# A change to a kernel

A Trainium2 kernel in raw Bass. Each change is traced through the code before it is run; then its result is given, and at the end why.

## The inputs

From the reference program:

~~~python
kernel_name = 'mk_metaformer_d1_conv_nchw256_r2_3c3033'
~~~

The reference program's inputs, by name, type and shape:

~~~text
x: float32 [1, 128, 40, 40]
L0_conv_w_qkv: float32 [384, 128]
L0_conv_b_qkv: float32 [384]
L0_conv_w_proj: float32 [128, 128]
L0_conv_b_proj: float32 [128]
L0_ffn_router_w: float32 [8, 128]
L0_ffn_w1: float32 [8, 128, 128]
L0_ffn_b1: float32 [8, 128]
L0_ffn_w2: float32 [8, 128, 128]
L0_ffn_b2: float32 [8, 128]
~~~

## The kernel

This version passes the check below. Parts that the changes do not touch are left out, as marked.

~~~python
from contextlib import ExitStack
import numpy as np
import concourse.bass as bass
from concourse import mybir
F32 = mybir.dt.float32
I32 = mybir.dt.int32
ALU = mybir.AluOpType
ACT = mybir.ActivationFunctionType
AX = mybir.AxisListType.X
C = 128
HEADS = 8
HC = C // HEADS
SZ = 40
L = SZ * SZ
K = 17
PAD = K // 2
K2 = K * K
PS = SZ + 2 * PAD
IMG = 3168
IMGP = PS + IMG
SLAB = (PS + 1) * K
NU = 9
FRONT, REAR = C - 1 - K, C - 1
GAP = REAR + FRONT
ZBUF = GAP + C * SLAB
NZK, NZV = 4, 4
SKEW = 1079
BIG = 1e30
Q = 400
NQ = L // Q
NB = 3
NC3 = 3 * C + K
KTW = NU * C + K
GW = 26
YP = SZ + 2 * 8 - 1
KH = SZ + 8
BOFF = 135
BW = 334
TKW = 216
NCC = HC - 1
GIMG = (SZ - 1) * PS + SZ + NCC
TW = 32
NTW = C // TW
TS = TW // HC
NPS = TS + 1
PW, PL = 34, 8
PN = PL + PW * SZ + 4
NR = 23
E8 = 8
TT = 100
NT = L // TT
def lanes():
    s = C - 1 - np.arange(C)
    co = 97 * s % C
    assert ((K2 * co) % C == s).all()
    return s, co, K2 * co // C
# ... lines 57 to 80 left out
    hot = (hs[:, None] == np.arange(8)[None]) & (r[:, None] != 0)
# ... lines 82 to 92 left out
    off, at, parts = 0, {}, []
    for n, a in t.items():
        a = np.asarray(a, np.float32).reshape(C, -1)
        at[n] = (off, a.shape[1])
        off += a.shape[1]
        parts.append(a)
    return at, np.ascontiguousarray(np.concatenate(parts, 1))
CAT, CTAB = consts()
def touched_tile(u, i):
    top = 8 * u + TS * i + NPS - 2
    ys = [y for y in range(SZ) if 8 * u + TS * i - GW <= y + y // HC <= top]
    return (ys[0], ys[-1] + 1) if ys else None
def blocks(x, t):
    pos = []
    for k in range(4 * t, 4 * t + 4):
        for h in range(8):
            if 0 <= k - h < SZ:
                pos += [K * k - h + x, K * k - h + x + HC - 1]
    return [d for d in (0, 1) if min(pos) // C <= t // 2 + d <= max(pos) // C]
def turns(x):
    olds = [x - 2, x - 1] if x >= 2 else [x - 1]
    if len(olds) == 2 and olds[0] // K == olds[1] // K:
        return [("turn2", olds[0] % K, olds[0] // K)]
    return [("turn1", o % K, o // K) for o in olds]
def program(nc, x_in, wq_t, wqr_t, wk_t, wv_t, wp_t, bq_rot, bq_s, bkv, bproj, rw_t, w1, b1_t, w2, b2, ctab, out):
    with ExitStack() as ctx:
        def sb(name, cols, dt=F32):
            return ctx.enter_context(nc.sbuf_tensor(name, [C, cols], dt))
        def sem(name):
            return ctx.enter_context(nc.semaphore(name))
        def dram(name, n):
            return nc.dram_tensor(name, [n], F32, kind="Internal")
        def v(t, off, *dims, parts=C, p0=0):
            pitch = t[:].ap[0][0]
            return bass.AP(t[:].tensor, t[:].offset + p0 * pitch + off, [[pitch, parts]] + [list(d) for d in dims])
        def dv(t, off, *dims):
            return bass.AP(t[:].tensor, off, [list(d) for d in dims])
        con = sb("con", CTAB.shape[1])
        def cv(name, *dims, off=0, parts=C):
            o, n = CAT[name]
            return v(con, o + off, *(dims or [(1, n)]), parts=parts)
        kimg, vimg = sb("kimg", IMGP), sb("vimg", IMGP)
        xt, xln = sb("xt", L), sb("xln", L)
        qrot, sbd, ebd = sb("qrot", SZ * YP), sb("sbd", SZ * YP), sb("ebd", L)
        wide = sb("wide", 2 * L)
        frot = wide[:, 0:L]
        tok = frot
        lg = wide[:, L:2 * L]
        qy = ebd
        den, rt = sb("den", SZ * NB), sb("rt", SZ * NB)
        uv = [sb(f"uv{i}", SLAB) for i in range(2)]
        sk = [sb(f"sk{i}", NU * C) for i in range(2)]
        zt = sb("zt", 3 * NU * C)
        slabs = sb("slabs", 2 * NU * C + 2 * KTW + 4 * 8 * KH + 2 * 8 * KH)
        sv = [slabs[:, i * NU * C:(i + 1) * NU * C] for i in range(2)]
        a0 = 2 * NU * C
        kt = [slabs[:, a0 + i * KTW:a0 + (i + 1) * KTW] for i in range(2)]
        a0 += 2 * KTW
        wb = [slabs[:, a0 + i * 8 * KH:a0 + (i + 1) * 8 * KH] for i in range(4)]
        a0 += 4 * 8 * KH
        inj = [slabs[:, a0 + i * 8 * KH:a0 + (i + 1) * 8 * KH] for i in range(2)]
        scn, exb = sb("scn", 2 * NB * NC3), sb("exb", 2 * NB * NC3)
        ex = [exb[:, i * NB * NC3:(i + 1) * NB * NC3] for i in range(2)]
        lowest = sb("lowest", 2 * NB)
        pm = [sb(f"pm{i}", PN) for i in range(2)]
        mx = [sb(f"mx{i}", 4 * SZ) for i in range(2)]
        hotp = [sb(f"hotp{i}", 8 * SZ) for i in range(2)]
        osel = sb("osel", NPS * SZ)
        pr = [sb(f"pr{i}", L) for i in range(2)]
        wq2, wqr, wk, wv, wp = sb("wq2", 2 * C), sb("wqr", C), sb("wk", C), sb("wv", C), sb("wp", C)
        qspread = [sv, kt]
        prod = [pr[0], pr[1], ebd, pr[1]]
        gk, gk_own = wide, scn
        gv, gv_own = zt, kimg
        rexp = zt
        bqr, bqs, bk2, bp = sb("bqr", SZ), sb("bqs", HC), sb("bk2", 2), sb("bp", 1)
        rw, b1s, b2s = sb("rw", E8), sb("b1s", E8), sb("b2s", C)
        w1s, w2s = sk
        mean_w = sb("mean_w", C)
        epst = sb("epst", 2)
        stat = sb("stat", 2 * NT)
        hb = [v((kimg, vimg)[e // 4], e % 4 * Q, (1, Q)) for e in range(E8)]
        hw = [v(scn, i * Q, (1, Q)) for i in range(2)]
        combt = sbd
        ps = ctx.enter_context(nc.psum_tensor("ps", [C, 8 * 512], F32))
        def bank(b, *dims, off=0, parts=C, p0=0):
            return v(ps, 512 * b + off, *dims, parts=parts, p0=p0)
        kimd, vimd = dram("kimd", (C + 2 * HC) * IMGP), dram("vimd", (C + 2 * HC) * IMGP)
        zsl = dram("zsl", (NZK + NZV) * ZBUF + GAP)
        frd = dram("frd", 2 * C * L)
        combd = dram("combd", E8 * L)
        names = """x_in w_q w_kv w_late consts const_set zero_img zero_buf gaps_in
            mean_ready centred sq_ready var_ready std_ready rstd_ready rstd_spread normed
            k_ready v_ready k_copied v_copied qt_ready qt_copied q_spread
            bq_scaled qy_ready qy_copied qr_ready qr_copied
            kim_out kim_in vim_out vim_in gk_ready gv_ready
            zslab zt_ready zt_copied
            pq_ready kprod kpair kacc sb_copied
            slab_copied w_ready inj_ready kt_half kt_turned scores_done shifted exps pt_done mask_ready masked
            hot eb_red av_done o_used fd_ready
            eb_perm vprod vacc rot_out nat_in zsum rden rexp_ready r_nat att_nat proj_done
            resid logit_ready route comb_ready comb_t comb_copied
            h_ready comb_out c_ready gelu_done weighted y_done y_evac y_sum out_sent""".split()
        S = {n: sem(n) for n in names}
        zstored = [sem(f"zstored{i}") for i in range(2)]
        zskewed = [sem(f"zskewed{i}") for i in range(2)]
        stored = [sem(f"stored{i}") for i in range(2)]
        skewv = [sem(f"skewv{i}") for i in range(2)]
        weights_in = [sem(f"weights_in{k}") for k in range(1, NQ)]
        block = ctx.enter_context(nc.Block())
        ZORDER = (1, 2, 3, 0)
        RROWS = ((0, 16, 0), (9, 32, 16), (25, 40, 39))
        ROT = []
        for y in range(SZ):
            if not ROT or K * y // C != K * ROT[-1][0] // C:
                ROT.append([y, y])
            ROT[-1][1] = y + 1
        def zt_bank(n, g):
            return (4, 4, 0, 3)[n] + g if n < 3 else (3, 0, 1)[g]
        def zrow(b):
            return b * ZBUF + GAP
        def store_slab(eng, b, src, done):
            eng.dma_start(dv(zsl, zrow(b), (SLAB, C), (1, SLAB)), src[:]).then_inc(done, 16)
        def load_skewed(eng, b, dst, off, done):
            eng.dma_start(v(dst, off, (1, SKEW)),
                          dv(zsl, zrow(b) - FRONT, (SLAB + 1, C), (1, SKEW))).then_inc(done, 16)
        def images_out(eng, img, d, done):
            eng.dma_start(dv(d, 0, (IMGP, C), (1, IMGP)), img[:]).then_inc(done, 16)
            eng.dma_start(dv(d, C * IMGP, (IMGP, 2 * HC), (1, IMGP)), v(img, 0, (1, IMGP), parts=2 * HC)).then_inc(done, 16)
        def images_in(eng, d, before, own, done):
            n = 8 * NCC
            eng.dma_start(v(before, 0, (1, GIMG), parts=n),
                          dv(d, (2 * HC + 1) * IMGP + 17 * PS + K + 1 - HC, (IMGP + 1, NCC), (HC * IMGP, 8), (1, GIMG))
                          ).then_inc(done, 16)
            eng.dma_start(v(own, 0, (1, GIMG), parts=n),
                          dv(d, K + 1 - HC, (IMGP + 1, NCC), (HC * IMGP, 8), (1, GIMG))).then_inc(done, 16)
        def live(cc):
            return 8 * (NCC - cc)
        def weight_slab(j, e):
            return v(slabs, 2 * Q * e + Q * j, (1, Q))
        def weight_last(e):
            return v((qrot, ebd)[e // 4], e % 4 * Q, (1, Q))
        def lgv(i, *dims):
            return v(lg, i * NT * 8, *(dims or [(8, NT), (1, 8)]), parts=TT)
        mm = nc.tensor.matmul
        NROUTE = 26
        @block.sync
        def _(sp):
            sp.wait_ge(S["const_set"], 4)
            for k in range(NQ):
                sp.dma_start(xt[:, k * Q:(k + 1) * Q], x_in[:, k * Q:(k + 1) * Q]).then_inc(S["x_in"], 16)
            sp.dma_start(wk[:], wk_t).then_inc(S["w_kv"], 16)
            sp.dma_start(wv[:], wv_t).then_inc(S["w_kv"], 16)
            sp.dma_start(bk2[:], bkv).then_inc(S["w_kv"], 16)
            sp.dma_start(bp[:], bproj).then_inc(S["w_late"], 16)
            sp.dma_start(wp[:], wp_t).then_inc(S["w_late"], 16)
            sp.dma_start(rw[:], rw_t).then_inc(S["w_late"], 16)
            sp.dma_start(b1s[:], b1_t).then_inc(S["w_late"], 16)
            sp.dma_start(b2s[0:E8, :], b2).then_inc(S["w_late"], 16)
            sp.wait_ge(S["zero_buf"], 1)
            n = NZK + NZV + 1
# ... lines 254 to 256 left out
            def zk_store(n):
                sp.wait_ge(S["zslab"], n + 1)
                store_slab(sp, ZORDER[n], uv[n & 1], zstored[n & 1])
            def zk_load(n):
                sp.wait_ge(zstored[n & 1], 16 * (n // 2 + 1))
                if n >= 2:
                    sp.wait_ge(S["zt_ready"], 3 * (n - 1))
                load_skewed(sp, ZORDER[n], sk[n & 1], K * ZORDER[n], zskewed[n & 1])
            sp.wait_ge(S["zero_buf"], 4)
            sp.wait_ge(S["gaps_in"], 16)
            sp.wait_ge(S["kim_out"], 32)
            sp.wait_ge(S["normed"], NQ)
            images_in(sp, kimd, gk, gk_own, S["kim_in"])
            zk_store(0)
            zk_store(1)
            zk_load(0)
            zk_load(1)
            zk_store(2)
            zk_store(3)
            zk_load(2)
            zk_load(3)
            sp.wait_ge(S["v_copied"], NQ)
            images_out(sp, vimg, vimd, S["vim_out"])
            def store(x):
                sp.wait_ge(S["slab_copied"], x + 1)
                if x >= NZV:
                    sp.wait_ge(skewv[x & 1], 16 * ((x - NZV) // 2 + 1))
                store_slab(sp, NZK + x % NZV, uv[x & 1], stored[x & 1])
            def load(x):
                sp.wait_ge(stored[x & 1], 16 * (x // 2 + 1))
                if x < 2:
                    sp.wait_ge(S["pq_ready"], NQ * NCC)
                else:
                    sp.wait_ge(S["av_done"], x - 1)
                load_skewed(sp, NZK + x % NZV, sv[x & 1], 0, skewv[x & 1])
            store(0)
            store(1)
            load(0)
            load(1)
            for i in range(SZ):
                if i + 2 < SZ:
                    store(i + 2)
                if i == 0:
                    sp.wait_ge(S["zt_ready"], 3 * NZK)
                    sp.dma_start(v(w1s, 0, (C, E8), (1, C)), w1.rearrange("e d f -> d e f")).then_inc(S["w_late"], 16)
                    sp.dma_start(v(w2s, 0, (C, E8), (1, C)), w2.rearrange("e d f -> d e f")).then_inc(S["w_late"], 16)
                if 2 <= i:
                    load(i)
                if i == SZ - 3:
                    sp.wait_ge(S["kt_turned"], 36)
                    sp.wait_ge(S["vim_out"], 32)
                    sp.wait_ge(S["kim_out"], 32)
                    images_in(sp, vimd, gv, gv_own, S["vim_in"])
            sp.wait_ge(S["fd_ready"], SZ)
            for i in range(2):
                sp.dma_start(dv(frd, i * C * L, (L, C), (1, L)), frot[:]).then_inc(S["rot_out"], 16)
            sp.wait_ge(S["rot_out"], 32)
            sp.wait_ge(S["inj_ready"], SZ)
            for y0, y1 in ROT:
                r0 = K * y0 % C
                sp.dma_start(v(sbd, y0 * SZ, (SZ, y1 - y0), (1, SZ)),
                             dv(frd, r0 * L + y0 * SZ, (L, C), (K * L + SZ, y1 - y0), (1, SZ))
                             ).then_inc(S["nat_in"], 16)
# ... lines 320 to 333 left out
        def _(pool):
            gp = nc.gpsimd
            gp.memset(pm[0][:], 0.0).then_inc(S["zero_buf"], 1)
            gp.memset(kimg[:], 0.0).then_inc(S["zero_img"], 1)
            gp.memset(vimg[:], 0.0).then_inc(S["zero_img"], 1)
            pool.wait_ge(S["x_in"], 16 * NQ)
            pool.dma_start(con[:], ctab).then_inc(S["consts"], 16)
            gp.memset(pm[1][:], 0.0).then_inc(S["zero_buf"], 1)
            for i in range(2):
                gp.memset(sk[i][:], 0.0).then_inc(S["zero_buf"], 1)
            for i in range(2):
                gp.memset(v(sv[i], SKEW, (1, NU * C - SKEW)), 0.0).then_inc(S["zero_buf"], 1)
                gp.memset(v(kt[i], NU * C, (1, K)), 0.0).then_inc(S["zero_buf"], 1)
            gp.memset(qrot[:], 0.0).then_inc(S["zero_buf"], 1)
            gp.memset(sbd[:], 0.0).then_inc(S["zero_buf"], 1)
            def spread(x):
                if x >= 2:
                    pool.wait_ge(S["scores_done"], NB * (x - 1))
                for d in range(2):
                    gp.tensor_tensor(v(wb[2 * (x & 1) + d], 0, (64, 6), (8, 8), (1, 8)),
                                     cv("band", (8, 6), (K, 8), (1, 8), off=BOFF - 7 + x - C * d),
                                     v(qrot, x * YP, (8, 6), (1, 8), (1, 8)), ALU.mult).then_inc(S["w_ready"], 1)
            def boundary(x):
                gp.tensor_tensor(v(inj[x & 1], 0, (8, KH), (1, 8)), cv("hot_rev", (0, KH), (1, 8)),
                                 v(sbd, x * YP, (1, KH), (1, 8)), ALU.mult).then_inc(S["inj_ready"], 1)
            def mask(x):
                if x >= 2:
                    pool.wait_ge(S["masked"], x - 1)
                gp.tensor_tensor(v(mx[x & 1], 0, (SZ, 4), (1, SZ)), cv("rm", (SZ, 4), (1, SZ)),
                                 cv("cm", (SZ, 4), (0, SZ), off=x), ALU.mult).then_inc(S["mask_ready"], 1)
            def pick(x):
                pool.wait_ge(S["masked"], x + 1)
                if x >= 2:
                    pool.wait_ge(S["eb_red"], x - 1)
                gp.tensor_tensor(v(hotp[x & 1], 0, (8 * HC, 2), (8, HC), (1, 8)),
                                 v(pm[x & 1], PL, (HC * PW + 1, 2), (PW, HC), (1, 8)),
                                 cv("hot", (0, 2), (0, HC), (1, 8)), ALU.mult)
                gp.tensor_tensor(v(hotp[x & 1], 16 * HC, (8, 8), (1, 8)),
                                 v(pm[x & 1], PL + 2 * (HC * PW + 1), (PW, 8), (1, 8)),
                                 cv("hot", (0, 8), (1, 8)), ALU.mult).then_inc(S["hot"], 1)
            pool.wait_ge(S["consts"], 16)
            pool.wait_ge(S["qr_copied"], NQ)
            spread(0)
            spread(1)
            mask(0)
            mask(1)
            pool.wait_ge(S["sb_copied"], NQ)
            boundary(0)
            boundary(1)
            for i in range(SZ + 2):
                if 2 <= i + 1 < SZ:
                    spread(i + 1)
# ... lines 386 to 390 left out
                if i == SZ - 1:
                    pool.wait_ge(S["vim_in"], 32)
                    gp.tensor_tensor(v(gv, 0, (1, GIMG), parts=8 * NCC), v(gv, 0, (1, GIMG), parts=8 * NCC),
                                     v(gv_own, 0, (1, GIMG), parts=8 * NCC), ALU.subtract).then_inc(S["gv_ready"], 1)
            for k in range(NQ):
                pool.wait_ge(S["y_evac"], k + 1)
                gp.tensor_tensor(xln[:, k * Q:(k + 1) * Q], xln[:, k * Q:(k + 1) * Q],
                                 tok[:, k * Q:(k + 1) * Q], ALU.add).then_inc(S["y_sum"], 1)
        def norm_scalar(act, n0, src, dst, eps):
            for k in range(NQ):
                act.wait_ge(S["centred"], n0 + k + 1)
                nc.scalar.activation(dst[:, k * Q:(k + 1) * Q], src[:, k * Q:(k + 1) * Q], ACT.Square
                                     ).then_inc(S["sq_ready"], 1)
            act.wait_ge(S["var_ready"], n0 // NQ + 1)
            nc.scalar.activation(v(stat, 0, (1, NT), parts=TT), bank(0, (1, NT), parts=TT), ACT.Sqrt,
                                 bias=epst[0:TT, eps:eps + 1]).then_inc(S["std_ready"], 1)
        @block.scalar
        def _(act):
# ... lines 409 to 416 left out
            act.wait_ge(S["w_kv"], 48)
            def image(dst, b, ready, copied):
                act.wait_ge(S["zero_img"], b + 1)
                for k in range(NQ):
                    act.wait_ge(S[ready], k + 1)
                    nc.scalar.activation(v(dst, (PAD + 1 + 10 * k) * PS + PAD, (PS, 10), (1, SZ)),
                                         bank(k, (SZ, 10), (1, SZ)), ACT.Identity,
                                         bias=bk2[:, b:b + 1]).then_inc(S[copied], 1)
            def slab_of(img, x, dst):
                return nc.scalar.activation(v(dst, 0, (K, PS + 1), (1, K)), v(img, x, (PS, PS + 1), (1, K)), ACT.Copy)
            def zslab(n):
                act.wait_ge(S["k_copied"], NQ)
                if n >= 2:
                    act.wait_ge(zstored[n & 1], 16 * (n // 2))
                slab_of(kimg, K * ZORDER[n], uv[n & 1]).then_inc(S["zslab"], 1)
            def slab(x):
                if x < 2:
                    act.wait_ge(zstored[x & 1], 32)
                else:
                    act.wait_ge(stored[x & 1], 16 * (x // 2))
                slab_of(vimg, x, uv[x & 1]).then_inc(S["slab_copied"], 1)
            image(kimg, 0, "k_ready", "k_copied")
            zslab(0)
# ... lines 440 to 447 left out
            def zt_copy(n):
                for g in range(3):
                    act.wait_ge(S["zt_ready"], 3 * n + g + 1)
                    w = (4, 4, 1)[g] * C
                    if ZORDER[n]:
                        dst = [v(zt, (ZORDER[n] - 1) * NU * C + 4 * g * C, (1, w))]
                    else:
                        dst = [v(kt[i], 4 * g * C, (1, w)) for i in range(2)]
                    for d in dst:
                        last = nc.scalar.activation(d, bank(zt_bank(n, g), (1, w)), ACT.Copy)
                    last.then_inc(S["zt_copied"], 1)
# ... lines 459 to 481 left out
            def exps(x):
                if x >= 2:
                    act.wait_ge(S["pt_done"], x - 1)
                for g in range(NB):
                    act.wait_ge(S["shifted"], NB * x + g + 1)
                    a = g * NC3
                    nc.scalar.activation(v(ex[x & 1], a, (1, NC3)), v(scn, (x & 1) * NB * NC3 + a, (1, NC3)), ACT.Exp,
                                         scale=-1.0, bias=lowest[:, NB * (x & 1) + g:NB * (x & 1) + g + 1],
                                         accum_out=den[:, NB * x + g:NB * x + g + 1]).then_inc(S["exps"], 1)
# ... lines 491 to 498 left out
            def gelu(k, e, at):
                t = E8 * k + e
                act.wait_ge(S["h_ready"], t + 1)
                if at:
                    act.wait_ge(S["weighted"], t - (E8 - 1))
                nc.scalar.activation(hb[e], bank(e & 3 if at else e % 3, (1, Q)), ACT.Gelu, bias=b1s[:, e:e + 1]
                                     ).then_inc(S["gelu_done"], 1)
# ... lines 506 to 536 left out
        def _(pe):
# ... lines 538 to 540 left out
            for k in range(NQ):
                pe.wait_ge(S["normed"], k + 1)
                mm(bank(k, (1, Q)), wk[:], xln[:, k * Q:(k + 1) * Q], start=True, stop=True).then_inc(S["k_ready"], 1)
            pe.wait_ge(S["w_q"], 80)
            for t in range(NT):
# ... lines 546 to 549 left out
            for k in range(NQ):
                pe.wait_ge(S["k_copied"], k + 1)
                mm(bank(k, (1, Q)), wv[:], xln[:, k * Q:(k + 1) * Q], start=True, stop=True).then_inc(S["v_ready"], 1)
            for k in range(NQ):
                pe.wait_ge(S["qt_copied"], k + 1)
# ... lines 555 to 566 left out
            def zturn(n):
                pe.wait_ge(zskewed[n & 1], 16 * (n // 2 + 1))
                for g in range(3):
                    if n == 0:
                        pe.wait_ge(S["qy_copied"], NQ)
                    elif n == 1:
                        pe.wait_ge(S["zt_copied"], 3)
                    elif n == 2:
                        pe.wait_ge(S["kprod"], NQ * NCC)
                    else:
                        pe.wait_ge(S["zt_copied"], (6, 7, 8)[g])
                    for i in range((4, 4, 1)[g]):
                        last = nc.tensor.transpose(bank(zt_bank(n, g), (1, C), off=i * C),
                                                   v(sk[n & 1], (4 * g + i) * C, (1, C)), cv("ident", (1, C)))
                    last.then_inc(S["zt_ready"], 1)
            for cc in range(NCC + 3):
                for k in range(NQ):
                    if cc < NCC:
                        if cc == 0:
                            pe.wait_ge(S["qr_copied"], k + 1)
                        else:
                            pe.wait_ge(S["kprod"], NQ * (cc - 1) + k + 1)
# ... lines 589 to 597 left out
                if cc >= 2:
                    pair = cc // 2 - 1
                    pe.wait_ge(S["kpair"], pair + 1)
                    if pair == 0:
                        pe.wait_ge(S["zt_copied"], 6)
                    n = live(2 * pair)
                    for k in (0, 1) if cc % 2 == 0 else (2, 3):
                        last = mm(bank(4 + k, (1, Q)), cv("unperm", (1, C), parts=n),
                                  v(prod[2 * pair & 3], k * Q, (1, Q), parts=n),
                                  start=(pair == 0), stop=(2 * pair == NCC - 1), skip_group_check=True)
                    if cc & 1:
                        last.then_inc(S["kacc"], 1)
            def scores(x):
                for g in range(NB):
                    if g == 0:
                        if x == 0:
                            pe.wait_ge(S["zt_copied"], 3 * NZK)
                        else:
                            pe.wait_ge(S["kt_turned"], x)
                        pe.wait_ge(S["w_ready"], 2 * x + 2)
                        pe.wait_ge(S["inj_ready"], x + 1)
                    if x >= 1:
                        pe.wait_ge(S["shifted"], NB * (x - 1) + g + 1)
                    need = {i: blocks(x, NTW * g + i) for i in range(NTW)}
                    def score(i, n):
                        t = NTW * g + i
                        d = need[i][n]
                        mm(bank(g, (1, NC3), parts=TW, p0=TW * i), v(wb[2 * (x & 1) + d], t * TW, (1, TW)),
                           v(kt[x & 1], (t // 2 + d) * C, (1, NC3)), start=(n == 0), stop=False, skip_group_check=True)
                    def join(i):
                        t = NTW * g + i
                        return mm(bank(g, (1, C), parts=TW, p0=TW * i), v(inj[x & 1], t * TW, (1, TW)),
                                  cv("ident", (1, C)), start=False, stop=True, skip_group_check=True)
                    for i in range(NTW):
                        score(i, 0)
                    twice = [i for i in range(NTW) if len(need[i]) == 2]
                    for i in twice:
                        score(i, 1)
                    for i in [i for i in range(NTW) if i not in twice] + twice:
                        last = join(i)
                    last.then_inc(S["scores_done"], 1)
            def turn_probs(x):
                if x >= 1:
                    pe.wait_ge(S["masked"], x)
                for g in range(NB):
                    pe.wait_ge(S["exps"], NB * x + g + 1)
                    for lw in range(3):
                        nc.tensor.transpose(bank(3 + lw, (8, HC), (7, 8), off=C * g + 7),
                                            v(ex[x & 1], g * NC3 + lw * C, (1, C)), cv("ident", (1, C)))
                    last = mm(bank(7, (2, HC), (1, 2), off=2 * HC * g + 1, parts=K),
                              v(ex[x & 1], g * NC3 + 3 * C, (1, K)), cv("ident", (8, HC), (1, 2), off=6),
                              start=True, stop=True, skip_group_check=True)
                last.then_inc(S["pt_done"], 1)
            def products(x):
                pe.wait_ge(S["masked"], x + 1)
                pe.wait_ge(skewv[x & 1], 16 * (x // 2 + 1))
                if x >= 1:
                    pe.wait_ge(S["o_used"], x)
                parts = [(u, i, *touched_tile(u, i)) for u in range(NU) for i in range(NTW) if touched_tile(u, i)]
                for u, i, a, z in parts:
                    at0 = PL + PW * a + 8 * u + TS * i - 1 - a
                    final = not any(q[0] > u and q[1] == i for q in parts)
                    last = mm(bank(6, (1, NPS * (z - a)), off=NPS * a, parts=TW, p0=TW * i),
                              v(sv[x & 1], u * C + TW * i, (1, TW)),
                              v(pm[x & 1], at0, (PW - 1, z - a), (1, NPS)),
                              start=(u == 0), stop=final, skip_group_check=True)
                last.then_inc(S["av_done"], 1)
            pe.wait_ge(S["sb_copied"], NQ)
            zturn(2)
            zturn(3)
            for i in range(SZ + 2):
# ... lines 669 to 672 left out
                if 0 <= i - 2 < SZ:
                    products(i - 2)
            pe.wait_ge(S["shifted"], NB * SZ)
            pe.wait_ge(S["masked"], SZ)
            pe.wait_ge(S["o_used"], SZ)
            for k in range(NQ):
                pe.wait_ge(S["eb_red"], SZ)
                mm(bank(k, (1, Q)), cv("perm"), ebd[:, k * Q:(k + 1) * Q], start=True, stop=True
                   ).then_inc(S["eb_perm"], 1)
# ... lines 682 to 689 left out
            pe.wait_ge(S["vprod"], NQ * NCC)
            pe.wait_ge(S["rexp_ready"], NB)
            for k in range(NQ):
                first = True
# ... lines 694 to 701 left out
                last.then_inc(S["r_nat"], 1)
            pe.wait_ge(S["w_late"], 16 * 7)
            for k in range(NQ):
                pe.wait_ge(S["att_nat"], k + 1)
                mm(bank(k, (1, Q)), wp[:], frot[:, k * Q:(k + 1) * Q], start=True, stop=True
                   ).then_inc(S["proj_done"], 1)
            def logits():
                for t in range(NT):
                    last = mm(bank(3, (1, 8), off=8 * t, parts=TT), tok[:, t * TT:(t + 1) * TT], rw[:],
                              start=True, stop=True, skip_group_check=True)
                last.then_inc(S["logit_ready"], 1)
            norm_tensor(pe, NQ, xt, lambda k: [(S["resid"], k + 1)], logits)
            pe.wait_ge(S["normed"], NQ + 1)
            def up(k, e, at):
                t = E8 * k + e
                if at:
                    pe.wait_ge(S["gelu_done"], t - 3)
                elif e >= 3:
                    pe.wait_ge(S["gelu_done"], e - 2)
                mm(bank(e & 3 if at else e % 3, (1, Q)), v(w1s, e * C, (1, C)), v(xln, k * Q, (1, Q)),
                   start=True, stop=True).then_inc(S["h_ready"], 1)
            def spread(e):
                if e >= 2:
                    pe.wait_ge(S["weighted"], e - 1)
                for i in range(4):
                    last = nc.tensor.transpose(bank(2 + (e & 1), (1, TT), off=TT * i),
                                               v(lg, E8 * i + e, (0, C), parts=TT),
                                               cv("ident", (1, TT), parts=TT))
                last.then_inc(S["c_ready"], 1)
            def down(k, e, at):
                t = E8 * k + e
                if e == 0:
                    if at:
                        pe.wait_ge(S["y_evac"], k)
                    mm(bank(4, (1, Q)), b2s[:], v(combt, k * Q, (1, Q)),
                       start=True, stop=False, skip_group_check=True).then_inc(S["y_done"], 1)
                pe.wait_ge(S["weighted"], t + 1)
                mm(bank(4, (1, Q)), v(w2s, e * C, (1, C)), hw[e & 1], start=False, stop=(e == E8 - 1),
                   skip_group_check=True).then_inc(S["y_done"], 1)
# ... lines 741 to 763 left out
            def chunk(k, last):
                for e in range(E8):
                    if e < E8 - 2:
                        up(k, e + 2, 1)
                    elif not last:
                        up(k + 1, e - (E8 - 2), 1)
                    down(k, e, 1)
# ... lines 771 to 773 left out
        def normalise(dve, n0, k, cen, dst):
            c = slice(k * Q, (k + 1) * Q)
            dve.wait_ge(S["rstd_spread"], n0 + k + 1)
            nc.vector.tensor_tensor(dst[:, c], cen[:, c], bank(4 + k, (1, Q)), ALU.mult).then_inc(S["normed"], 1)
        def norm_vector(dve, n0, src, cen, dst, chunks):
            for k in range(NQ):
                c = slice(k * Q, (k + 1) * Q)
                dve.wait_ge(S["mean_ready"], n0 + k + 1)
                nc.vector.tensor_tensor(cen[:, c], src[:, c], bank(k, (1, Q)), ALU.subtract).then_inc(S["centred"], 1)
            dve.wait_ge(S["std_ready"], n0 // NQ + 1)
            nc.vector.reciprocal(v(stat, NT, (1, NT), parts=TT), v(stat, 0, (1, NT), parts=TT)).then_inc(S["rstd_ready"], 1)
            for k in range(chunks):
                normalise(dve, n0, k, cen, dst)
        @block.vector
        def _(dve):
# ... lines 789 to 813 left out
            for cc in range(NCC):
                n = live(cc)
                if cc >= 4 and cc % 2 == 0:
                    dve.wait_ge(S["kacc"], cc // 2 - 1)
                if cc >= 3 and cc % 2:
                    dve.wait_ge(S["kpair"], cc // 2)
                for k in range(NQ):
                    dve.wait_ge(S["pq_ready"], NQ * cc + k + 1)
                    nc.vector.scalar_tensor_tensor(v(prod[cc & 3], k * Q, (SZ, 10), (1, SZ), parts=n),
                                                   bank(k, (SZ, 10), (1, SZ), parts=n), bqs[0:n, cc:cc + 1],
                                                   v(gk, cc + 10 * k * PS, (PS, 10), (1, SZ), parts=n),
                                                   ALU.add, ALU.mult).then_inc(S["kprod"], 1)
                if cc & 1:
                    a, b = prod[cc & 2], prod[(cc & 2) + 1]
# ... lines 828 to 830 left out
                elif cc == NCC - 1:
                    dve.wait_ge(S["kprod"], NQ * NCC)
                    nc.vector.memset(rt[:], 0.0).then_inc(S["kpair"], 1)
            halves = [0]
            def turn(x):
                dve.wait_ge(S["zt_copied"], 3 * NZK)
                if x >= 2:
                    dve.wait_ge(S["scores_done"], NB * (x - 1))
                todo = turns(x)
                for n, (name, ph, a) in enumerate(todo):
                    if n:
                        last.then_inc(S["kt_half"], 1)
                        halves[0] += 1
                        dve.wait_ge(S["kt_half"], halves[0])
                    last = nc.vector.copy_predicated(v(kt[x & 1], 0, (C, NU), (1, C)),
                                                     cv(name, (9, NU), (1, C), off=(1 - C - ph) % K).bitcast(I32),
                                                     v(zt, a * NU * C, (C, NU), (1, C)))
                last.then_inc(S["kt_turned"], 1)
            def shift(x, g):
                dve.wait_ge(S["scores_done"], NB * x + g + 1)
                if x >= 2:
                    dve.wait_ge(S["exps"], NB * (x - 2) + g + 1)
                i = NB * (x & 1) + g
                nc.vector.tensor_tensor_reduce(v(scn, i * NC3, (1, NC3)), bank(g, (1, NC3)), cv("pos"), 1.0, 3e38,
                                               ALU.add, ALU.min, lowest[:, i:i + 1]).then_inc(S["shifted"], 1)
            def weigh(x):
                dve.wait_ge(S["pt_done"], x + 1)
                dve.wait_ge(S["mask_ready"], x + 1)
                if x >= 2:
                    dve.wait_ge(S["av_done"], x - 1)
                    dve.wait_ge(S["hot"], x - 1)
                p_, m_ = pm[x & 1], mx[x & 1]
                for a, n in ((0, HC), (1, HC), (2, 8)):
                    tt(v(p_, PL + a * (HC * PW + 1), (PW, n), (8, 3), (1, 8)),
                       bank(3, (8, n), (512, 3), (1, 8), off=56 + 8 * HC * a),
                       v(m_, HC * a, (1, n), (SZ, 3), (0, 8)), ALU.mult)
                tt(v(p_, PL + 24, (HC * PW + 1, 2), (PW, HC), (1, 2), parts=K),
                   bank(7, (2 * HC, 2), (2, HC), (1, 2), off=2, parts=K),
                   v(m_, 3 * SZ, (HC, 2), (1, HC), (0, 2), parts=K), ALU.mult)
                tt(v(p_, PL + 24 + 2 * (HC * PW + 1), (PW, 8), (1, 2), parts=K),
                   bank(7, (2, 8), (1, 2), off=2 + 4 * HC, parts=K),
                   v(m_, 3 * SZ + 2 * HC, (1, 8), (0, 2), parts=K), ALU.mult).then_inc(S["masked"], 1)
            def pick_out(x):
                dve.wait_ge(S["av_done"], x + 1)
                if x >= 1:
                    dve.wait_ge(S["fd_ready"], x)
                tt(osel[:], bank(6, (1, NPS * SZ)), cv("slot_o"), ALU.mult).then_inc(S["o_used"], 1)
            def boundary_probs(x):
                dve.wait_ge(S["hot"], x + 1)
                nc.vector.tensor_reduce(v(ebd, x, (SZ, SZ)), v(hotp[x & 1], 0, (8, SZ), (1, 8)), AX, ALU.add
                                        ).then_inc(S["eb_red"], 1)
            def pick_sum(x):
                dve.wait_ge(S["o_used"], x + 1)
                nc.vector.tensor_reduce(v(frot, x, (SZ, SZ)), v(osel, 0, (NPS, SZ), (1, NPS)), AX, ALU.add
                                        ).then_inc(S["fd_ready"], 1)
            dve.wait_ge(S["consts"], 16)
            dve.wait_ge(S["kacc"], HC // 2)
            turn(1)
            for i in range(SZ + 3):
                if 0 <= i - 3 < SZ:
                    pick_out(i - 3)
                    boundary_probs(i - 3)
                    pick_sum(i - 3)
                if 2 <= i + 1 < SZ:
                    turn(i + 1)
                if i < SZ:
                    for g in range(NB):
                        shift(i, g)
                if 0 <= i - 1 < SZ:
                    weigh(i - 1)
            dve.wait_ge(S["exps"], NB * SZ)
            nc.vector.reciprocal(rt[:], den[:]).then_inc(S["rden"], 1)
            dve.wait_ge(S["gv_ready"], 1)
            for cc in range(NCC):
                n = live(cc)
                if cc >= 2:
                    dve.wait_ge(S["vacc"], cc - 1)
                for k in range(NQ):
                    dve.wait_ge(S["eb_perm"], k + 1)
                    tt(v(pr[cc & 1], k * Q, (SZ, 10), (1, SZ), parts=n), bank(k, (SZ, 10), (1, SZ), parts=n),
                       v(gv, cc + 10 * k * PS, (PS, 10), (1, SZ), parts=n), ALU.mult).then_inc(S["vprod"], 1)
            dve.wait_ge(S["rden"], 1)
            dve.wait_ge(S["vprod"], NQ * NCC)
            for g, (a, z, o) in enumerate(RROWS):
                tt(v(rexp, SZ * o, (SZ, z - a), (1, SZ)), v(rt, g, (0, z - a), (NB, SZ)),
                   cv("row_of", (1, z - a), (0, SZ), off=a - (HC * g - 7)), ALU.mult).then_inc(S["rexp_ready"], 1)
            dve.wait_ge(S["nat_in"], 16 * len(ROT))
            dve.wait_ge(S["vacc"], NCC)
            for k in range(NQ):
                c = slice(k * Q, (k + 1) * Q)
                tt(sbd[:, c], sbd[:, c], bank(4 + k, (1, Q)), ALU.add).then_inc(S["zsum"], 1)
            for k in range(NQ):
                c = slice(k * Q, (k + 1) * Q)
                dve.wait_ge(S["zsum"], k + 1)
                dve.wait_ge(S["r_nat"], k + 1)
                tt(frot[:, c], sbd[:, c], bank(k, (1, Q)), ALU.mult).then_inc(S["att_nat"], 1)
            for k in range(NQ):
                c = slice(k * Q, (k + 1) * Q)
# ... lines 929 to 933 left out
            count = [0]
            def link(ins, last=False, chunk=None):
                count[0] += 1
                ins.then_inc(S["route"], 1)
                if chunk is not None:
                    normalise(dve, NQ, chunk, tok, xln)
                if not last:
                    dve.wait_ge(S["route"], count[0])
            col = lambda i, bc=False: v(lg, 11 * NT * 8 + i * NT, (1, NT), *([(0, 8)] if bc else []), parts=TT)
            iota = cv("iota", (0, NT), (1, 8), parts=TT)
# ... lines 944 to 971 left out
            def weighted(k, e, at, weight):
                t = E8 * k + e
                dve.wait_ge(S["gelu_done"], t + 1)
                if at == 0:
                    dve.wait_ge(S["c_ready"], t + 1)
                if e >= 2:
                    dve.wait_ge(S["y_done"], (E8 + 1) * k + e)
                elif at:
                    dve.wait_ge(S["y_done"], (E8 + 1) * k + e - 1)
                tt(hw[e & 1], hb[e], weight, ALU.mult
                   ).then_inc(S["weighted"], 1)
            def finish(k):
                dve.wait_ge(S["y_done"], (E8 + 1) * k + E8 + 1)
                tt(v(tok, k * Q, (1, Q)), v(xt, k * Q, (1, Q)), bank(4, (1, Q)), ALU.add).then_inc(S["y_evac"], 1)
# ... lines 986 to 997 left out
def kernel(x, L0_conv_w_qkv, L0_conv_b_qkv, L0_conv_w_proj, L0_conv_b_proj,
# ... lines 999 to 1022 left out
    args = [nc.dram_tensor(n, list(a.shape), F32, kind="ExternalInput").ap() for n, a in arrays.items()]
    out = nc.dram_tensor("out", [C, L], F32, kind="ExternalOutput").ap()
# ... lines 1025 to 1028 left out
~~~

## The check

Each version is built for the chip and then run in the instruction-level simulator with its race detector on. The run must end, and the outputs must be finite and agree with the reference within bounds. A version can fail by a data race, a semaphore race, a deadlock, NaN or inf, wrong values, a read of memory that it has not written, or a refusal by the build. The simulator fills memory that was never written with NaN and refuses most reads of bytes that still belong to an earlier tile.

## Change 1, to the kernel above

~~~diff
--- before.py
+++ after.py
@@ -34,9 +34,11 @@
 GW = 26
 YP = SZ + 2 * 8 - 1
 KH = SZ + 8
-BOFF = 135
-BW = 334
+BOFF = 80
+BW = 208
+HB = C // 2
 TKW = 216
+NSPLIT = 4
 NCC = HC - 1
 GIMG = (SZ - 1) * PS + SZ + NCC
 TW = 32
@@ -102,13 +104,18 @@
     top = 8 * u + TS * i + NPS - 2
     ys = [y for y in range(SZ) if 8 * u + TS * i - GW <= y + y // HC <= top]
     return (ys[0], ys[-1] + 1) if ys else None
-def blocks(x, t):
-    pos = []
-    for k in range(4 * t, 4 * t + 4):
-        for h in range(8):
-            if 0 <= k - h < SZ:
-                pos += [K * k - h + x, K * k - h + x + HC - 1]
-    return [d for d in (0, 1) if min(pos) // C <= t // 2 + d <= max(pos) // C]
+def halves_of(x):
+    full, split = [], []
+    for t in range(NB * NTW):
+        pos = [K * k - h + x + e for k in range(4 * t, 4 * t + 4) for h in range(8) if 0 <= k - h < SZ for e in (0, HC - 1)]
+        if min(pos) >= HB * (t + 1):
+            full.append(1)
+        else:
+            full.append(0)
+            if max(pos) >= HB * (t + 2):
+                split.append(t)
+    assert full == sorted(full) and all(b - a == 1 for a, b in zip(split, split[1:])) and len(split) <= NSPLIT
+    return full, split
 def turns(x):
     olds = [x - 2, x - 1] if x >= 2 else [x - 1]
     if len(olds) == 2 and olds[0] // K == olds[1] // K:
@@ -141,14 +148,16 @@
         qy = ebd
         den, rt = sb("den", SZ * NB), sb("rt", SZ * NB)
         uv = [sb(f"uv{i}", SLAB) for i in range(2)]
-        sk = [sb(f"sk{i}", NU * C) for i in range(2)]
+        skb = sb("skb", 2 * NU * C)
+        sk = [skb[:, i * NU * C:(i + 1) * NU * C] for i in range(2)]
         zt = sb("zt", 3 * NU * C)
         slabs = sb("slabs", 2 * NU * C + 2 * KTW + 4 * 8 * KH + 2 * 8 * KH)
         sv = [slabs[:, i * NU * C:(i + 1) * NU * C] for i in range(2)]
         a0 = 2 * NU * C
         kt = [slabs[:, a0 + i * KTW:a0 + (i + 1) * KTW] for i in range(2)]
         a0 += 2 * KTW
-        wb = [slabs[:, a0 + i * 8 * KH:a0 + (i + 1) * 8 * KH] for i in range(4)]
+        wb = [slabs[:, a0 + i * 8 * KH:a0 + (i + 1) * 8 * KH] for i in range(2)]
+        wsplit = [slabs[:, a0 + (i + 2) * 8 * KH:a0 + (i + 3) * 8 * KH] for i in range(2)]
         a0 += 4 * 8 * KH
         inj = [slabs[:, a0 + i * 8 * KH:a0 + (i + 1) * 8 * KH] for i in range(2)]
         scn, exb = sb("scn", 2 * NB * NC3), sb("exb", 2 * NB * NC3)
@@ -158,12 +167,15 @@
         mx = [sb(f"mx{i}", 4 * SZ) for i in range(2)]
         hotp = [sb(f"hotp{i}", 8 * SZ) for i in range(2)]
         osel = sb("osel", NPS * SZ)
-        pr = [sb(f"pr{i}", L) for i in range(2)]
+        prb = sb("prb", 2 * L)
+        pr = [prb[:, i * L:(i + 1) * L] for i in range(2)]
+        kh = [prb[:, i * KTW:(i + 1) * KTW] for i in range(2)]
         wq2, wqr, wk, wv, wp = sb("wq2", 2 * C), sb("wqr", C), sb("wk", C), sb("wv", C), sb("wp", C)
         qspread = [sv, kt]
         prod = [pr[0], pr[1], ebd, pr[1]]
         gk, gk_own = wide, scn
-        gv, gv_own = zt, kimg
+        gv, gv_own = zt, skb
+        qhalf = kimg
         rexp = zt
         bqr, bqs, bk2, bp = sb("bqr", SZ), sb("bqs", HC), sb("bk2", 2), sb("bp", 1)
         rw, b1s, b2s = sb("rw", E8), sb("b1s", E8), sb("b2s", C)
@@ -188,8 +200,8 @@
             kim_out kim_in vim_out vim_in gk_ready gv_ready
             zslab zt_ready zt_copied
             pq_ready kprod kpair kacc sb_copied
-            slab_copied w_ready inj_ready kt_half kt_turned scores_done shifted exps pt_done mask_ready masked
-            hot eb_red av_done o_used fd_ready
+            qhalf_in slab_copied w_ready inj_ready kt_half kt_turned scores_done shifted exps pt_done mask_ready masked
+            kh_zero hot eb_red av_done o_used fd_ready
             eb_perm vprod vacc rot_out nat_in zsum rden rexp_ready r_nat att_nat proj_done
             resid logit_ready route comb_ready comb_t comb_copied
             h_ready comb_out c_ready gelu_done weighted y_done y_evac y_sum out_sent""".split()
@@ -198,6 +210,7 @@
         zskewed = [sem(f"zskewed{i}") for i in range(2)]
         stored = [sem(f"stored{i}") for i in range(2)]
         skewv = [sem(f"skewv{i}") for i in range(2)]
+        kh_in = [sem(f"kh_in{i}") for i in range(2)]
         weights_in = [sem(f"weights_in{k}") for k in range(1, NQ)]
         block = ctx.enter_context(nc.Block())
         ZORDER = (1, 2, 3, 0)
@@ -234,6 +247,18 @@
             return v((qrot, ebd)[e // 4], e % 4 * Q, (1, Q))
         def lgv(i, *dims):
             return v(lg, i * NT * 8, *(dims or [(8, NT), (1, 8)]), parts=TT)
+        def bands(x):
+            full, split = halves_of(x)
+            todo = []
+            for dst, b, tiles in ((0, 0, [t for t in range(NB * NTW) if not full[t]]),
+                                  (0, 1, [t for t in range(NB * NTW) if full[t]]), (1, 2, split)):
+                for o in range(2):
+                    own = tiles[o::2]
+                    if own:
+                        todo.append((dst, split[0] if dst else 0, own[0], len(own), b))
+            return todo
+        def bands_until(x):
+            return sum(len(bands(i)) for i in range(x + 1))
         mm = nc.tensor.matmul
         NROUTE = 26
         @block.sync
@@ -273,6 +298,11 @@
             zk_load(1)
             zk_store(2)
             zk_store(3)
+            sp.wait_ge(S["qr_copied"], NQ)
+            sp.wait_ge(S["zslab"], NZK)
+            for i in range(2):
+                sp.dma_start(v(qhalf, 0, (1, SZ * YP), parts=HB, p0=HB * i), v(qrot, 0, (1, SZ * YP), parts=HB, p0=HB * (1 - i))
+                             ).then_inc(S["qhalf_in"], 16)
             zk_load(2)
             zk_load(3)
             sp.wait_ge(S["v_copied"], NQ)
@@ -289,24 +319,36 @@
                 else:
                     sp.wait_ge(S["av_done"], x - 1)
                 load_skewed(sp, NZK + x % NZV, sv[x & 1], 0, skewv[x & 1])
+            def half_blocks(x):
+                if x == 0:
+                    sp.wait_ge(S["zt_copied"], 3 * NZK)
+                    sp.wait_ge(S["kacc"], HC // 2)
+                else:
+                    sp.wait_ge(S["kt_turned"], x)
+                a, b = kh[x & 1], kt[x & 1]
+                sp.dma_start(v(a, 0, (1, KTW), parts=HB), v(b, 0, (1, KTW), parts=HB, p0=HB)).then_inc(kh_in[x & 1], 16)
+                sp.dma_start(v(a, 0, (1, KTW - C), parts=HB, p0=HB), v(b, C, (1, KTW - C), parts=HB)
+                             ).then_inc(kh_in[x & 1], 16)
             store(0)
             store(1)
             load(0)
             load(1)
+            half_blocks(0)
+            half_blocks(1)
             for i in range(SZ):
                 if i + 2 < SZ:
                     store(i + 2)
-                if i == 0:
-                    sp.wait_ge(S["zt_ready"], 3 * NZK)
-                    sp.dma_start(v(w1s, 0, (C, E8), (1, C)), w1.rearrange("e d f -> d e f")).then_inc(S["w_late"], 16)
-                    sp.dma_start(v(w2s, 0, (C, E8), (1, C)), w2.rearrange("e d f -> d e f")).then_inc(S["w_late"], 16)
+                    half_blocks(i + 2)
                 if 2 <= i:
                     load(i)
                 if i == SZ - 3:
                     sp.wait_ge(S["kt_turned"], 36)
                     sp.wait_ge(S["vim_out"], 32)
-                    sp.wait_ge(S["kim_out"], 32)
+                    sp.wait_ge(S["zt_ready"], 3 * NZK)
                     images_in(sp, vimd, gv, gv_own, S["vim_in"])
+            sp.wait_ge(S["gv_ready"], 1)
+            sp.dma_start(v(w1s, 0, (C, E8), (1, C)), w1.rearrange("e d f -> d e f")).then_inc(S["w_late"], 16)
+            sp.dma_start(v(w2s, 0, (C, E8), (1, C)), w2.rearrange("e d f -> d e f")).then_inc(S["w_late"], 16)
             sp.wait_ge(S["fd_ready"], SZ)
             for i in range(2):
                 sp.dma_start(dv(frd, i * C * L, (L, C), (1, L)), frot[:]).then_inc(S["rot_out"], 16)
@@ -349,10 +391,11 @@
             def spread(x):
                 if x >= 2:
                     pool.wait_ge(S["scores_done"], NB * (x - 1))
-                for d in range(2):
-                    gp.tensor_tensor(v(wb[2 * (x & 1) + d], 0, (64, 6), (8, 8), (1, 8)),
-                                     cv("band", (8, 6), (K, 8), (1, 8), off=BOFF - 7 + x - C * d),
-                                     v(qrot, x * YP, (8, 6), (1, 8), (1, 8)), ALU.mult).then_inc(S["w_ready"], 1)
+                for dst, d0, a, n, b in bands(x):
+                    gp.tensor_tensor(v((wb, wsplit)[dst][x & 1], TW * (a - d0), (2 * TW, n), (8, 4), (1, 8)),
+                                     cv("band", (8, n), (K, 4), (1, 8), off=BOFF - 7 + x + 4 * a - HB * b),
+                                     v((qrot, qhalf)[(a + b) & 1], x * YP + 4 * a, (8, n), (1, 4), (1, 8)), ALU.mult
+                                     ).then_inc(S["w_ready"], 1)
             def boundary(x):
                 gp.tensor_tensor(v(inj[x & 1], 0, (8, KH), (1, 8)), cv("hot_rev", (0, KH), (1, 8)),
                                  v(sbd, x * YP, (1, KH), (1, 8)), ALU.mult).then_inc(S["inj_ready"], 1)
@@ -373,6 +416,7 @@
                                  cv("hot", (0, 8), (1, 8)), ALU.mult).then_inc(S["hot"], 1)
             pool.wait_ge(S["consts"], 16)
             pool.wait_ge(S["qr_copied"], NQ)
+            pool.wait_ge(S["qhalf_in"], 32)
             spread(0)
             spread(1)
             mask(0)
@@ -608,31 +652,32 @@
                     if cc & 1:
                         last.then_inc(S["kacc"], 1)
             def scores(x):
+                full, split = halves_of(x)
                 for g in range(NB):
                     if g == 0:
                         if x == 0:
                             pe.wait_ge(S["zt_copied"], 3 * NZK)
                         else:
                             pe.wait_ge(S["kt_turned"], x)
-                        pe.wait_ge(S["w_ready"], 2 * x + 2)
+                        pe.wait_ge(kh_in[x & 1], 32 * (x // 2 + 1))
+                        pe.wait_ge(S["kh_zero"], 2)
+                        pe.wait_ge(S["w_ready"], bands_until(x))
                         pe.wait_ge(S["inj_ready"], x + 1)
                     if x >= 1:
                         pe.wait_ge(S["shifted"], NB * (x - 1) + g + 1)
-                    need = {i: blocks(x, NTW * g + i) for i in range(NTW)}
-                    def score(i, n):
-                        t = NTW * g + i
-                        d = need[i][n]
-                        mm(bank(g, (1, NC3), parts=TW, p0=TW * i), v(wb[2 * (x & 1) + d], t * TW, (1, TW)),
-                           v(kt[x & 1], (t // 2 + d) * C, (1, NC3)), start=(n == 0), stop=False, skip_group_check=True)
+                    def score(i, n, w, first):
+                        b = NTW * g + i + n
+                        mm(bank(g, (1, NC3), parts=TW, p0=TW * i), w, v((kt, kh)[b & 1][x & 1], b // 2 * C, (1, NC3)),
+                           start=first, stop=False, skip_group_check=True)
                     def join(i):
                         t = NTW * g + i
                         return mm(bank(g, (1, C), parts=TW, p0=TW * i), v(inj[x & 1], t * TW, (1, TW)),
                                   cv("ident", (1, C)), start=False, stop=True, skip_group_check=True)
                     for i in range(NTW):
-                        score(i, 0)
-                    twice = [i for i in range(NTW) if len(need[i]) == 2]
+                        score(i, full[NTW * g + i], v(wb[x & 1], (NTW * g + i) * TW, (1, TW)), True)
+                    twice = [t - NTW * g for t in split if t // NTW == g]
                     for i in twice:
-                        score(i, 1)
+                        score(i, 2, v(wsplit[x & 1], (NTW * g + i - split[0]) * TW, (1, TW)), False)
                     for i in [i for i in range(NTW) if i not in twice] + twice:
                         last = join(i)
                     last.then_inc(S["scores_done"], 1)
@@ -644,6 +689,7 @@
                     for lw in range(3):
                         nc.tensor.transpose(bank(3 + lw, (8, HC), (7, 8), off=C * g + 7),
                                             v(ex[x & 1], g * NC3 + lw * C, (1, C)), cv("ident", (1, C)))
+                for g in range(NB):
                     last = mm(bank(7, (2, HC), (1, 2), off=2 * HC * g + 1, parts=K),
                               v(ex[x & 1], g * NC3 + 3 * C, (1, K)), cv("ident", (8, HC), (1, 2), off=6),
                               start=True, stop=True, skip_group_check=True)
@@ -885,17 +931,20 @@
                                         ).then_inc(S["fd_ready"], 1)
             dve.wait_ge(S["consts"], 16)
             dve.wait_ge(S["kacc"], HC // 2)
+            for i in range(2):
+                nc.vector.memset(v(kh[i], KTW - C, (1, C), parts=HB, p0=HB), 0.0).then_inc(S["kh_zero"], 1)
+            dve.wait_ge(S["kh_zero"], 2)
             turn(1)
             for i in range(SZ + 3):
                 if 0 <= i - 3 < SZ:
                     pick_out(i - 3)
                     boundary_probs(i - 3)
                     pick_sum(i - 3)
-                if 2 <= i + 1 < SZ:
-                    turn(i + 1)
                 if i < SZ:
                     for g in range(NB):
                         shift(i, g)
+                if i + 2 < SZ:
+                    turn(i + 2)
                 if 0 <= i - 1 < SZ:
                     weigh(i - 1)
             dve.wait_ge(S["exps"], NB * SZ)
~~~

### Trace

1. Hunks in order.
   - Constants: BOFF 80, BW 208, HB 64, NSPLIT.
   - `blocks` becomes `halves_of`.
   - `sk` become slices of `skb`; `wb` drops to 2 and `wsplit` is added; `pr` become slices of `prb`, and `kh` aliases `prb`. `gv_own` becomes `skb` and `qhalf` becomes `kimg`.
   - Semaphores: `qhalf_in`, `kh_zero`, `kh_in[2]`. New helper `bands`.
   - Sync: swapped qrot copies, `half_blocks`, and expert weight loads moved after `gv_ready`.
   - Pool: banded `spread` and its wait.
   - PE: `scores` uses kt/kh by parity; the bank 7 matmuls of `turn_probs` get their own loop.
   - Vector: kh tail memsets; `turn(i + 2)` runs after the shifts of i.

2. `halves_of` by hand.
   - Tile 11: min 741+x, max 790+x. It is full from x=27 (768), and 832 is never reached.
   - Tile 10: min 673+x, full from 31; max 742+x, split from 26 to 30.
   - Tile 9: min 605+x, full from 35; split 26..34.
   - Tile 8: full at 39; split 30..38.
   - Tile 7: split from 34. Tile 6: max 474+x, split at 38 and 39.
   - Split sets: x=26 {9,10}, x=30 {8,9,10}, x=34 {7,8,9}, x=38 {6,7,8}, x=39 {6,7}. All are contiguous and at most 3 long, and the full lists are sorted. The assert holds.

3. Does the band index leave the 208-column table? The offset is 73 + x + 4a - 64b, with inner reach 3·17+7 = 58.
   - b=0: the largest x+4t of a non-full tile is 70 (t=11 x=26, t=10 x=30), so the last index is 201.
   - b=1: x=39, t=11 gives 150; the smallest start is 73+27+44-64 = 80.
   - b=2: the smallest start is x=26, a=9: 7; a=6, x=38 also gives 7.
   All indices lie in 7..201. The table's contents are in the left-out part of `consts`. The outer step 8 equals 8·17-128, and the start term 4a equals 17·4a-64a, so position minus base agrees with the old form.

4. Is the rotated q right on odd bases? The base is 64(a+b). `(qrot, qhalf)[(a + b) & 1]` picks qhalf for odd bases, and qhalf partition p holds qrot partition p±64, which is position mod 128 shifted by 64. The tiles of `tiles[o::2]` share parity. The qrot index is x·55 + 4a + 8m + i + h, reaching 47+7 = 54 < 55. Output columns 32(a-d0) + 64m + 8i + h fill wb completely, since every tile is in b=0 or b=1. `wsplit` holds at most 3·32 columns of 384, and PE reads it at `(t - split[0])*TW`.

5. Does kh hold the half-shifted blocks?
   - kh[p<64, c] = kt[p+64, c]; kh[p≥64, c] = kt[p-64, c+128]. Both are position 64+p of block c//128.
   - Base 64b for odd b is kh column (b//2)·128. The greatest b is 12, column 768, plus 401 = 1169 = KTW.
   - Lower partitions receive all 1169 columns. Upper ones receive 0..1040 by DMA and 1041..1168 by the memset. The two are disjoint, and PE waits for both `kh_in` and `kh_zero`. No unwritten byte is read.
   - The zeros stand for positions past the slab's 969.
   - Split tiles use n=2, base t+2, same parity, covering exactly the next 128 positions.

6. kh shares `prb`, where kh[0] is 0..1168 and kh[1] is 1169..2337 of 3200. Could PE still read prod there? Sync waits `kacc` 8 before `half_blocks(0)`, and Vector waits it before the memsets. The eighth kacc follows the last pair matmul. At the end Vector rewrites pr only after `eb_perm`, behind `shifted` 120, so scores(39) has finished. Both ends close.

7. Reuse per x. `half_blocks(x)` waits `kt_turned` x; turn(x) waited for `scores_done` 3(x-1), so scores(x-2) is done with kh[x&1]. Conversely turn(x+2) rewrites kt[x&1] only after scores(x), which waited for `kh_in[x&1]` at 32(x//2+1), so the DMA read is over. The next pair on that semaphore is issued only after that wait, so no early increments of a later pair fill the count. This meets the Trainium skill's DMA page, which demands the full increment and warns about sharing a semaphore among transfers in flight.

8. Is there a cycle through Sync? At i it does store(i+2), half_blocks(i+2), load(i).
   - half_blocks(2) needs turn(2), after shift(0), hence scores(0), which needs kh_in[0] = 32, already issued.
   - At i=20, turn(22) needs scores(20) and Vector's pick_out(17), weigh(18). weigh(18) needs av_done 17, so products only up to 16, and pick_out(17) needs products(17), whose load was issued. load(20) serves products(20), later.
   - At i=37, turn(39) needs scores(37).
   - scores(x) now also sits behind store(x), hence slab(x). ACT's loop order is left out. slab(x) before exps(x) is enough for progress, and nothing printed contradicts that.
   - Vector's turn(i+2) and PE's scores(i+1) do not cross, because turn(i+1) came one trip earlier.

9. qhalf over kimg. Columns 0..2199 fit 3224. Readers of kimg are the slabs (`zslab` 4) and `images_out` (`kim_out` 32, waited earlier on Sync). Later Gelu writes come long after Pool's reads. qr_copied is reached without zk_load(2), since the printed zturn(2) stands after the kprod loop. Pool waits `qhalf_in` 32, both copies. The queue needs no order between the two copies because their halves are disjoint.

10. The tail columns of kt, zeroed by Pool, are now read by Sync too. Sync waited only `zero_buf` 4, while those are increments 6 and 8. The qrot memset is increment 9 on the same queue, and qr_copied has to stand behind it; its wait is in an omitted line. Zero-fill precedes the half-copy through that chain if the omitted writer waits, as PE's reads also need.

11. gv_own in skb: 2239 columns of 2304. Sync waits `zt_ready` 12, so every transpose from sk is done. gv over zt columns below 2239 hits blocks a=0,1, last used by turn(35); the wait is 36. w1/w2 land after `gv_ready` 1, when Pool has read skb. `w_late` still totals 7·16. An ACT wait on it in omitted lines is not visible.

12. `turn_probs`: each g's exps wait occurs in the first loop, and the last matmul into bank 7 carries `pt_done`. PE matmuls complete in program order, per the tensor engine page. start=True clears bits, not data, so earlier bank 7 columns survive. The new operands are SBUF for Pool, with 3 free dimensions as before, and memory does not grow.

13. Weighing: no fault is found in the printed lines. The riskiest new access is the DMA read of kt[x&1] against the next turn, closed by `pe.wait_ge(kh_in[x & 1], 32 * (x // 2 + 1))` ahead of `scores_done`. The remaining doubt is ACT's hidden order and the unseen table. The forecast is that the version passes.

Verdict before the run: it passes the check (chance of passing: 85 in 100).

### Result

The version passed the check. It also gave the right result on a Trainium2 chip.

## Why change 1 passed

A near version failed with a data race:

~~~text
RaceCondition: Single-core race (core 0)
WRITE(prb) without proper synchronization with prior op WRITE(prb) which is DVE instruction #92, but this WRITE is only synchronized with DVE instructions through #91. The current op is SDMA packets on HWDGE queue of SP (qSPDynamicHW) engines 0,1,2,3,4,5,6,7,8,9,10,11,12,13,14,15 (#31 on engine 0).
Prior Instruction I-6196 : DVE Memset wait:S[kacc]>=8 out=[dt.float32@prb_set+1041:[[3200, 128], [1, 128]]] mode=Const constant=0  update:S[kh_zero]++1
[cut]
~~~

From that version to this one (the hunks that bear on the fault; 9 others are left out):

~~~diff
--- before.py
+++ after.py
@@ -926,5 +933,5 @@
             dve.wait_ge(S["kacc"], HC // 2)
             for i in range(2):
-                nc.vector.memset(v(kh[i], KTW - C, (1, C)), 0.0).then_inc(S["kh_zero"], 1)
+                nc.vector.memset(v(kh[i], KTW - C, (1, C), parts=HB, p0=HB), 0.0).then_inc(S["kh_zero"], 1)
             dve.wait_ge(S["kh_zero"], 2)
             turn(1)
~~~

The easiest break is the first fill of `kh[0]`. `half_blocks(0)` waits for `zt_copied` and `kacc` 8, but not for `kh_zero`. Vector's memsets also start at `kacc` 8, so nothing orders them against its copies.

What keeps this right is disjoint bytes:
- The first copy writes partitions 0..63, columns 0..1168.
- The second writes partitions 64..127, columns 0..1040.
- `nc.vector.memset(v(kh[i], KTW - C, (1, C), parts=HB, p0=HB), 0.0)` writes partitions 64..127, columns 1041..1168.

The near version had no `parts=HB, p0=HB`. Its message prints a memset at `prb_set+1041` over 128 partitions, waiting `S[kacc]>=8`, unordered with an SP DMA write of `prb`. Offset 1041 is `kh[0]`'s tail. The clashing DMA is likely the lower-half copy, the only one of the pair that reaches those columns. The rule, from the message, is that two writes of the same bytes need an order. `kh[1]` was ordered: `half_blocks(1)` waits for `kt_turned` 1, behind Vector's `kh_zero` 2.

Later reuse holds because `turn(x + 2)` waits for `scores_done`, and `scores(x)` waits for both copies through `kh_in[x & 1]`.

The trace in hindsight. The forecast was right. Step 5 decided it: it found copy and memset disjoint, the point where the near version failed, though it did not say that `half_blocks(0)` lacks a `kh_zero` wait. Step 7 closed reuse.

Step 5 is false in "The greatest b is 12, column 768", set down for kh. Base 12 is even and reads `kt`; the greatest odd base is 11, column 640, ending at 1040. So `scores` never reads the zeroed tail.

The pass settles, for the simulator, the doubts resting on left-out lines: ACT's order in step 8, the band table in step 3, the `qrot` memset chain in step 10, and a hidden `w_late` wait in step 11. The stated chip run also gave the right result.

To carry over. When a float32 buffer is filled by DMA copies and a memset that start from the same semaphore, compare their partition ranges as well as their columns, and require either disjoint bytes or a wait between them.
